# A change to a kernel

A Trainium2 kernel in raw Bass. Each change is traced through the code before it is run; then its result is given, and at the end why.

## The inputs

The reference program's inputs, by name, type and shape:

~~~text
x: float32 [32, 256, 256]
ctx_1024: float32 [32, 256, 256]
L0_xattn_Wq: float32 [256, 256]
L0_xattn_bq: float32 [256]
L0_xattn_Wk: float32 [256, 256]
L0_xattn_bk: float32 [256]
L0_xattn_Wv: float32 [256, 256]
L0_xattn_bv: float32 [256]
L0_xattn_Wo: float32 [256, 256]
L0_xattn_bo: float32 [256]
L0_ffn_P_w: float32 [64, 256]
L0_ffn_U1: float32 [12, 64]
L0_ffn_U2: float32 [12, 64]
L0_ffn_U3: float32 [12, 64]
L0_ffn_W1: float32 [12, 256, 256]
L0_ffn_W2: float32 [12, 256, 256]
L0_ffn_b2: float32 [12, 256]
L1_ffn_router_w: float32 [64, 256]
L1_ffn_w_gate: float32 [64, 256, 192]
L1_ffn_w_up: float32 [64, 256, 192]
L1_ffn_w_down: float32 [64, 192, 256]
L1_ffn_ws_gate_up: float32 [256, 384]
L1_ffn_ws_down: float32 [192, 256]
~~~

## The kernel

This version passes the check below. Parts that the changes do not touch are left out, as marked.

~~~python
from contextlib import ExitStack
import numpy as np
import concourse.bass as bass
from concourse import mybir
F32 = mybir.dt.float32
F32R = mybir.dt.float32r
BF16 = mybir.dt.bfloat16
U32 = mybir.dt.uint32
ALU = mybir.AluOpType
ACT = mybir.ActivationFunctionType
AX_X = mybir.AxisListType.X
P = 128
EPS = 1e-5
SENTINEL = -1.0e30
TAKEN = -3.0e30
EMPTIED = 4
class Queue:
    def __init__(self, engine):
        self.e, self.met = engine, {}
    def wait_ge(self, sem, value):
        if value > self.met.get(sem.name, 0):
            self.met[sem.name] = value
            self.e.wait_ge(sem, value)
class Steps:
    def __init__(self, sem):
        self.sem, self.n = sem, 0
    def up(self):
        self.n += 1
        return self.sem, 1
SUBS = 40
PLACES = {
# ... lines 32 to 39 left out
MIX = ((53.063, 54.25, 56.36, 56.586, 58.876, 59.074, 59.28, 59.675, 60.905, 61.588, 62.375, 63.353),
       (68.632, 70.778, 73.331, 73.951, 74.792, 77.507, 80.074, 83.518, 83.67, 83.94, 86.559, 88.123))
HALF = {"A": (-0.5, 9.5), "C": (99.5, 109.5)}
HALF_PLACES = {
# ... lines 44 to 56 left out
SCATTER = tuple(177.209 + 2.5 * i for i in range(16))
LAST = {2: {"d_swap": 178.6, "d_down": 180}, 1: {"d_up": 160, "d_swap": 166, "d_down": 168}}
LAST_SCATTER = {3: (166, 1.6), 2: (164.2, 1), 1: (164.2, 0.1)}
EMPTY = tuple(68 + 3.5 * i for i in range(16))
W_MIX = (-15, -13, -11, -9, -6, -3, 2, 4.5, 7, 8.5, 10, 12)
def pieces(NB, L, NE):
    halves = sorted((SUBS * b + HALF[kind][h], kind, b, h) for kind in "AC" for b in range(NB) for h in range(2))
    number = {u[1:]: i for i, u in enumerate(halves)}
    J = {}
# ... lines 66 to 69 left out
        for what, p in {**PLACES, **LAST.get(NB - b, {})}.items():
            piece = (what[:3], what[3], b) if what[:2] == "ln" else (what, b)
            placed.append((SUBS * b + p, piece))
        placed += [(SUBS * b + p, ("mix", b, n, e)) for n in range(2) for e, p in enumerate(MIX[n])]
        start, step = LAST_SCATTER.get(NB - b, (0, 0))
        placed += [(SUBS * b + (start + step * i if step else p), ("scatter", b, i)) for i, p in enumerate(SCATTER)]
        for kind in "AC":
            for h in range(2):
                job = (kind, b, J[kind, b], h, number[kind, b, h])
                for what, table in HALF_PLACES.items():
                    at = table[kind, h]
                    for i, p in enumerate(at):
                        placed.append((SUBS * b + HALF[kind][h] + p, (what, *job, i) if len(at) > 1 else (what, *job)))
    placed.sort(key=lambda v: v[0])
    yield from (piece for _, piece in placed)
    for e in range(NE + 2):
        if e < NE:
            yield ("e_turn", e)
        if e < NE and e % 2:
            yield ("e_same", e // 2)
        if 0 <= e - 1 < NE:
            yield ("e_gate", e - 1)
        if e >= 2:
            yield ("e_down", e - 2)
def build(nc, x_in, ctx_in, ctxT_in, wqT_in, wkvT_in, woT_in, qk_cols_in, bv_cols_in, bo_in, pw_in, uT_in,
          w1T_in, w2T_in, b2_in, wgu_in, wd_in, wsgu_in, wsd_in, out_pad):
    NB, S, D = x_in.shape
    T = NB * S
    TILES = S // P
    DT = D // P
    H, HD = 16, D // 16
    PAIRS = H // 2
    HP = PAIRS // 2
    ROWS = P // 2
    L = w1T_in.shape[1]
    KR = 3
    NE = wgu_in.shape[0]
    CAP = 128
    FH = wgu_in.shape[4]
    FC = FH // 2
    ROW = D + NE + 1
    SLOTS = NE * CAP
    NXB = 5
    NU = 4
    K1, K2 = 3 * HD, 3 * HD + 2
    HB, HQ = 32, 4
    TERMS = ((0, 0), (1, 0), (0, 1))
    QUERY_PARTS, KEY_PARTS = zip(*TERMS)
    order = list(pieces(NB, L, NE))
    slots_dram = nc.dram_tensor("expert_slots", (SLOTS, ROW), F32, kind="Internal").ap()
    ctx = ExitStack()
    with ctx:
        def sb(name, shape, dt=F32):
            return ctx.enter_context(nc.sbuf_tensor(name, list(shape), dt))
        def ps(name):
            return ctx.enter_context(nc.psum_tensor(name, [P, 512], F32))
        def sem(name):
            return ctx.enter_context(nc.semaphore(name))
        def sems(name, n):
            return [sem(f"{name}{i}") for i in range(n)]
        identr = sb("identr", (P, P), F32R)
        ident = identr[:, :].bitcast(F32)
        before = sb("before", (P, P), BF16)
# ... lines 133 to 138 left out
        number_mem = sb("numbers", (P, 4))
        token_no, spare_row, id_step, id_flag = (number_mem[:, i:i + 1] for i in range(4))
# ... lines 141 to 157 left out
        X = [x_mem[:, i] for i in range(NXB)]
# ... lines 159 to 216 left out
        NS = len(stage)
        empty_rows = row[0][:, 0, :]
        NW, NX, NY, NID = 5, 8, 6, 8
        WGU = 2 * DT * FH
# ... lines 221 to 225 left out
        down_mem = [t[0:FC, 0:2 * D].rearrange("p (a d) -> p a d", a=2) for t in down_flat]
        erow = [t[:, :, :].rearrange("p n s -> p (n s)")[:, i * ROW:(i + 1) * ROW].bitcast(F32)
                for t in q_st for i in range(3)][0:NX]
        eid = [sidx[0][:, 0, i:i + 1] for i in range(NID)]
        exT = [t[:, i, :].rearrange("p (a t) -> p a t", a=DT) for t in xhat for i in range(2)]
        ehid = [router_mem[0:FC, 1, :, i * P:(i + 1) * P] for i in range(2)]
        ey = [X[i // 2][:, i % 2, :] for i in range(NY)]
        same = [hid[:, i, 0:P] for i in range(2)]
        misc = ps("misc")
        mixp_mem, first, second = (ctx.enter_context(nc.psum_tensor(n, [P, 2, 512], F32)) for n in ("mixp", "first", "second"))
        mixp, bank1, bank2 = ([mem[:, k, :] for k in range(2)] for mem in (mixp_mem, first, second))
        attn_out = ps("attn_out")
        gates = misc[:, :].rearrange("p (t n) -> p t n", t=TILES)[:, :, NE:NE + FH]
        q_dram = nc.dram_tensor("q_parts", (2 * NB, D, 3, S), F32, kind="Internal").ap()
        k_dram = nc.dram_tensor("k_parts", (2, NB, D, 3, S), F32, kind="Internal").ap()
        c_w, c_init, c_add = sem("weights_in"), sem("slots_init"), sem("combine")
        c_stage = sems("stage_in", NS)
        c_x = sems("x_in", 2)
        c_ctxT, c_ctx = sem("ctxT_in"), sem("ctx_in")
        c_q, c_k, c_kc = sem("q_parts_out"), sem("k_parts_out"), sem("ctx_parts_out")
        c_spread = sems("spread_in", 3)
        c_m = sems("max_rows", 2)
        c_out = sems("out_store", 2)
        c_scat = sems("dispatch", 2)
        c_gu, c_down = sems("gate_up_in", NW), sems("down_in", NW)
        c_er = sems("expert_rows", NX)
        p_const = sem("pool_const")
        p_c, p_v, p_xc, p_mask = (sem(f"pool_{n}") for n in ("ctx_lo", "v", "xc", "mask"))
        p_pow = {k: sem(f"pool_pow{k}") for k in "ARCD"}
        a_id, a_g, a_w, a_b = sem("act_ident"), sem("act_g"), sem("act_w"), sem("act_b")
        a_c, a_qt, a_k, a_q, a_v, a_ot, a_rt, a_ht, a_dt, a_ex = (
# ... lines 257 to 264 left out
        t_same, t_dup = sem("pe_same"), sem("pe_dup")
        t_s1, t_mx, t_s2, t_av, t_out = (sem(f"pe_{n}") for n in ("s1", "mx", "s2", "av", "out"))
        v_zero, v_g, v_w, v_bo, v_b = (sem(f"dve_{n}") for n in ("zero", "g", "w", "bo", "b"))
        v_seq = sem("dve_seq")
# ... lines 269 to 272 left out
        v_ld, v_mask, v_row, v_cnt, v_idx, v_h1, v_h2, v_xd, v_id, v_eh, v_ey = (
            sem(f"dve_{n}") for n in ("ldiff", "mask", "row", "cnt", "idx", "h1", "h2", "xd", "id", "eh", "ey"))
        v_same = sem("dve_same")
# ... lines 276 to 283 left out
        FIRST = len(kv_srcs)
        CHUNKS = len(chunks)
        HALVES = 4 * NB
        def q_parts_of(J):
            return sum(2 if kind == "A" else 1 for (kind, _), j in job_J.items() if j <= J)
        def in_mixp(b, kind, j):
            return kind == "C" and b == NB - 1 and j % 2 == 1
        def out_rows(b):
            return out_pad[b * S:(b + 1) * S, :].rearrange("(t p) d -> p t d", p=P)
        def x_count(b):
            return 16 * (b // 2 + 1)
        def twice(v):
            return v.rearrange("(a d) -> a d", a=1).broadcast_to([2, D])
        def row_block(buf, k, r0, rows):
            return buf[ROWS * k + r0:ROWS * k + r0 + rows, :, :].bitcast(F32)
        def heads_of(src, h, k):
            return src[h * P:(h + 1) * P, :, :].rearrange("(n k r) m s -> k (r m) n s", k=2, r=HD)[k]
        def sync_program(sp):
            sp.e.dma_start(b_raw, twice(bo_in)).then_inc(c_w, 16)
            for dst, src in ((qk_cols[:, :, :], qk_cols_in), (bv_cols[:, :, :], bv_cols_in),
                             (b2_raw, b2_in), (pw[:, :], pw_in), (uT[:, :], uT_in),
                             (wsgu[:, :, :], wsgu_in), (wsd[:, :, :], wsd_in)):
                sp.e.dma_start(dst, src).then_inc(c_w, 16)
            def store_parts(dst, parts, which, sem_):
                for m, i in enumerate(which):
                    sp.e.dma_start(dst[:, m, :].rearrange("(c p) s -> p c s", p=P), parts[i][:, :, :].bitcast(F32)).then_inc(
                        sem_, 16)
# ... lines 311 to 313 left out
            for what, *a in order:
# ... lines 315 to 322 left out
                elif what == "load_ctx":
                    b, = a
                    sp.wait_ge(p_c, b)
                    sp.wait_ge(p_v, min(NB, max(0, b - 3)))
                    sp.e.dma_start(ctxT[:, :, :], ctxT_in[b].rearrange("(a p) s -> p a s", p=P)).then_inc(c_ctxT, 16)
                elif what == "load_v":
# ... lines 329 to 341 left out
                elif what in ("store_A", "store_C"):
                    b, = a
                    J = job_J[what[-1], b]
# ... lines 345 to 371 left out
                elif what == "empty":
                    n = a[0] * EMPTIED
                    sp.wait_ge(p_const, 1)
                    sp.e.dma_start(slots[:, n:n + EMPTIED, :],
                                   empty_rows.unsqueeze(1).broadcast_to([P, EMPTIED, ROW])).then_inc(c_init, 16)
                    if n + EMPTIED == NE:
                        for i in range(2):
                            sp.e.dma_start(out_pad[T + i * P:T + (i + 1) * P, :], empty_rows[:, 0:D]).then_inc(c_init, 16)
                elif what == "e_turn":
                    e, = a
                    if e == 0:
                        sp.wait_ge(t_av, 2 * HALVES)
                        sp.wait_ge(v_w, CHUNKS)
                        def load_expert(n):
                            sp.e.dma_start(ewgu[n], wgu_in[n]).then_inc(c_gu[n], 16)
                            sp.e.dma_start(down_mem[n], wd_in[n]).then_inc(c_down[n], 16)
# ... lines 388 to 393 left out
                        for s_ in c_scat:
                            sp.wait_ge(s_, 128 * NB)
                        for n in range(NX):
                            sp.e.dma_start(erow[n], slots_dram[n * CAP:(n + 1) * CAP, :]).then_inc(c_er[n], 16)
                            if n == 2:
                                for s_ in c_out:
                                    sp.wait_ge(s_, 16 * (NB // 2))
                                load_expert(3)
                                load_expert(4)
                elif what == "e_gate":
                    e = a[0] + NW
                    if e < NE:
                        sp.wait_ge(t_eg, e - NW + 1)
                        sp.e.dma_start(ewgu[e % NW], wgu_in[e]).then_inc(c_gu[e % NW], 16)
                elif what == "e_down":
                    e = a[0] + NW
                    if e < NE:
                        sp.wait_ge(t_ed, e - NW + 1)
                        sp.e.dma_start(down_mem[e % NW], wd_in[e]).then_inc(c_down[e % NW], 16)
                    e = a[0] + NX
                    if e < NE:
                        sp.wait_ge(v_ey, e - NX + 1)
                        sp.wait_ge(v_id, 2 * ((e - NX) // 2 + 1))
                        sp.e.dma_start(erow[e % NX], slots_dram[e * CAP:(e + 1) * CAP, :]).then_inc(c_er[e % NX], 16)
            sp.wait_ge(c_add, 16 * NE)
            sp.wait_ge(c_init, 16 * (NE // EMPTIED + 2))
        def gpsimd_program(pool):
            own = Steps(sem("pool_own"))
            ident0 = hid[:, 0, 0:P]
            pool.e.memset(ident0, 0.0).then_inc(*own.up())
            pool.wait_ge(own.sem, own.n)
            pool.e.affine_select(out=ident0, in_=ident0, compare_op=ALU.not_equal, fill=1.0, base=0,
                                 pattern=[[-1, P]], channel_multiplier=1).then_inc(p_id, 1)
            pool.e.memset(before[:, :], 1.0).then_inc(*own.up())
            pool.wait_ge(own.sem, own.n)
            pool.e.affine_select(out=before[:, :], in_=before[:, :], compare_op=ALU.is_ge, fill=0.0, base=-1,
                                 pattern=[[1, P]], channel_multiplier=-1).then_inc(*own.up())
            pool.e.memset(ones_bf[:, :], 1.0).then_inc(*own.up())
            pool.e.memset(minus_half[:, :], -0.5).then_inc(*own.up())
            pool.e.iota(token_no, [[0, 1]], base=0, channel_multiplier=1,
                        allow_small_or_imprecise_dtypes=True).then_inc(*own.up())
            pool.e.memset(empty_rows, 0.0).then_inc(*own.up())
            pool.e.iota(expert_end[:, :], [[-CAP, NE]], base=SLOTS, channel_multiplier=0,
                        allow_small_or_imprecise_dtypes=True).then_inc(*own.up())
            pool.wait_ge(own.sem, own.n)
            pool.e.tensor_scalar(spare_row, token_no, float(T + P), None, ALU.add).then_inc(*own.up())
            pool.e.tensor_scalar(empty_rows[:, ROW - 1:ROW], token_no, float(T), None, ALU.add).then_inc(p_const, 1)
            pool.e.memset(low_rows[:, :], -1.0).then_inc(*own.up())
            pool.e.memset(b_rows[:, :].bitcast(F32), 0.0).then_inc(*own.up())
# ... lines 443 to 460 left out
            for what, *a in order:
# ... lines 462 to 481 left out
                elif what == "c_done":
# ... lines 483 to 485 left out
                    pool.e.tensor_tensor(X[b % NXB][:, :, :], X[b % NXB][:, :, :], ctx_o[:, :, :],
                                         ALU.add).then_inc(p_xc, 1)
                elif what == "d_top":
                    b, = a
                    pool.wait_ge(v_mask, b + 1)
                    pool.wait_ge(t_pos, b)
                    pool.e.tensor_copy(pmask_bf[:, :, :], pmask[:, :, :]).then_inc(p_mask, 1)
                elif what == "s1":
                    begun = 4 * a[4] + a[5] + 1
                elif what == "scatter":
                    b, i = a
                    t, k = divmod(i, 8)
                    pool.wait_ge(v_idx, b + 1)
                    pool.wait_ge(v_row, b + 1)
                    pool.wait_ge(v_norm["D"], 2 * b + 2)
                    pool.wait_ge(c_init, 16 * (NE // EMPTIED + 2))
                    pool.wait_ge(t_s1, begun)
                    pool.e.indirect_dma_start(
                        out=slots_dram, out_offset=bass.IndirectOffsetOnAxis(ap=sidx[b % 2][:, t, k:k + 1], axis=0),
                        in_=row[b % 2][:, t, :], in_offset=None, bounds_check=SLOTS - 1,
                        oob_is_err=False).then_inc(c_scat[b % 2], 16)
                elif what == "e_down" and a[0] % 2:
                    pair = a[0] // 2
                    pool.wait_ge(c_out[0], 16 * (NB // 2))
                    pool.wait_ge(c_out[1], 16 * (NB // 2))
                    pool.wait_ge(c_init, 16 * (NE // EMPTIED + 2))
                    pool.wait_ge(v_id, 2 * (pair + 1))
                    pool.wait_ge(c_add, 32 * pair)
                    for e in (2 * pair, 2 * pair + 1):
                        pool.wait_ge(v_ey, e + 1)
                        pool.e.indirect_dma_start(
                            out=out_pad, out_offset=bass.IndirectOffsetOnAxis(ap=eid[e % NID], axis=0), in_=ey[e % NY],
                            in_offset=None, bounds_check=T + 2 * P - 1, oob_is_err=True, compute_op=ALU.add).then_inc(
                                c_add, 16)
            pool.wait_ge(c_add, 16 * NE)
        def scalar_program(act):
            act.wait_ge(p_id, 1)
            act.e.copy(identr[:, :], hid[:, 0, 0:P]).then_inc(a_id, 1)
            act.wait_ge(c_w, 16 * 8)
            def split_hi(c):
                act.wait_ge(c_stage[c % NS], 16 * (c // NS + 1))
                act.e.copy(chunks[c][0][0], stage[c % NS][:, 0:chunks[c][2]]).then_inc(a_w, 1)
            def load_chunk(c):
                if c >= NS:
                    act.wait_ge(v_w, c - NS + 1)
                act.e.dma_start(stage[c % NS][:, 0:chunks[c][2]], chunks[c][1]).then_inc(c_stage[c % NS], 16)
            act.wait_ge(t_g, 1)
            act.e.copy(gT[0], misc[:, 0:DT * 64].rearrange("p (t n) -> p t n", t=DT)[:, :, 0:3 * L]).then_inc(a_g, 1)
            act.wait_ge(v_bo, 1)
            act.wait_ge(p_const, 2)
# ... lines 536 to 542 left out
            def hi(parts, sem_):
                act.e.copy(parts[0][:, :, :], misc[:, :].rearrange("p (a b) -> p a b", a=DT)).then_inc(sem_, 1)
            def hi_biased(parts, qk, sem_):
                for c in range(DT):
                    act.e.activation(parts[0][:, c, :], misc[:, c * S:(c + 1) * S], ACT.Identity,
                                     bias=qk_cols[:, qk, c:c + 1]).then_inc(sem_, 1)
            for what, *a in order:
# ... lines 550 to 560 left out
                elif what == "q_turn":
                    b, = a
                    act.wait_ge(t_qt, b + 1)
                    act.wait_ge(t_o, max(0, b - 1))
                    hi(a_parts, a_qt)
                elif what == "k_proj":
# ... lines 567 to 578 left out
                elif what in ("q_proj", "c_turn"):
                    b, = a
                    J = job_J["A" if what == "q_proj" else "C", b]
# ... lines 582 to 608 left out
                elif what == "s2":
                    kind, b, J, h, u, j = a
                    act.wait_ge(t_s2, 4 * u + j + 1)
                    act.wait_ge(t_av, max(0, 2 * (u - 1) + j // 2 + 1))
                    act.wait_ge(v_w, CHUNKS)
                    act.e.activation(exps[:, j % NU, :, :, :].rearrange("p k t s -> p (k t s)"),
                                     second[:, :, :].rearrange("p k s -> p (k s)"), ACT.Exp, scale=0.25).then_inc(a_e, 1)
                elif what == "av" and a[5] == 1:
# ... lines 617 to 619 left out
                    act.wait_ge(v_b, 1)
                    act.e.copy(out_sb[:, :, :].rearrange("p g s -> p (g s)"), attn_out[:, :]).then_inc(a_out, 1)
                elif what == "r_top":
                    b, = a
# ... lines 624 to 652 left out
                elif what == "e_turn":
# ... lines 654 to 657 left out
                    else:
                        act.wait_ge(t_q, HALVES // 2)
                        act.wait_ge(t_rt, NB)
                    act.e.copy(exT[e % 4], (misc, bank1[0])[e % 2][:, 0:D].rearrange("p (a t) -> p a t", a=DT)).then_inc(a_ex, 1)
                elif what == "e_gate":
                    e, = a
# ... lines 664 to 668 left out
        def vector_program(dve):
# ... lines 670 to 673 left out
            dve.e.memset(top3[:, :, :, KR:], SENTINEL).then_inc(*seq.up())
            dve.e.memset(attn_out[:, :], 0.0).then_inc(*seq.up())
            dve.wait_ge(v_seq, seq.n)
            dve.e.memset(seen_cnt[0][:, :], 0.0).then_inc(v_zero, 1)
# ... lines 678 to 681 left out
            dve.wait_ge(t_bo, 1)
            dve.e.tensor_tensor(b_raw, b_raw, mixp[0][0:2, 0:D], ALU.add).then_inc(v_bo, 1)
            dve.wait_ge(a_b, 1)
            dve.wait_ge(p_const, 2)
            dve.e.scalar_tensor_tensor(b_rows[0:2, :], b_rows[0:2, :].bitcast(F32), low_rows[0:2, :], b_raw,
                                       ALU.mult, ALU.add).then_inc(v_b, 1)
            dve.wait_ge(a_b, 2)
            dve.e.scalar_tensor_tensor(b2, b2.bitcast(F32), low_rows[B2, :], b2_raw, ALU.mult, ALU.add).then_inc(v_b, 1)
            def split_lo(c):
                dve.wait_ge(a_w, c + 1)
                dve.e.tensor_tensor(chunks[c][0][1], stage[c % NS][:, 0:chunks[c][2]], chunks[c][0][0].bitcast(F32),
                                    ALU.subtract).then_inc(v_w, 1)
            for c in range(FIRST):
                split_lo(c)
            def lo(parts, sem_):
                dve.e.tensor_tensor(parts[1][:, :, :], misc[:, :].rearrange("p (a b) -> p a b", a=DT),
                                    parts[0][:, :, :].bitcast(F32), ALU.subtract).then_inc(sem_, 1)
            def lo_biased(parts, qk, sem_):
                for c in range(DT):
                    dve.e.scalar_tensor_tensor(parts[1][:, c, :], misc[:, c * S:(c + 1) * S], qk_cols[:, qk, c:c + 1],
                                               parts[0][:, c, :].bitcast(F32), ALU.add, ALU.subtract).then_inc(sem_, 1)
            for what, *a in order:
# ... lines 704 to 775 left out
                elif what == "s1":
                    kind, b, J, h, u, j = a
                    dve.wait_ge(t_s1, 4 * u + j + 1)
                    dve.e.tensor_reduce(nm[u % 2][:, :, 2 * j:2 * j + 2].rearrange("p t k -> p k t"),
                                        (mixp_mem if in_mixp(b, kind, j) else first)[:, :, :].rearrange(
                                            "p k (t s) -> p k t s", t=TILES), AX_X, ALU.max,
                                        negate=True).then_inc(v_max, 1)
                elif what == "max_rows":
                    kind, b, J, h, u = a
                    v = nm[u % 2][:, :, :].rearrange("p t (n k) -> p t k n", k=2)
                    np_ = nmp[u % 2]
                    dve.wait_ge(v_max, 4 * u + 4)
                    dve.wait_ge(t_mx, max(0, u - 1))
                    dve.e.tensor_copy(np_[:, :, 0, :, :], v).then_inc(v_nm, 1)
                    dve.wait_ge(v_nm, 2 * u + 1)
                    dve.e.tensor_tensor(np_[:, :, 1, :, :], v, np_[:, :, 0, :, :].bitcast(F32),
                                        ALU.subtract).then_inc(v_nm, 1)
                elif what == "out_turn":
# ... lines 794 to 801 left out
                    dve.e.tensor_tensor(
                        ctx_o[:, :, h * P:(h + 1) * P].rearrange("p t (h r) -> p t h r", r=HD), o[:, :, :, 0:HD],
                        rsum[:, :, :].unsqueeze(3).broadcast_to([P, TILES, H // 2, HD]), ALU.mult).then_inc(v_co, 1)
                elif what == "o_proj":
                    b, = a
                    dve.wait_ge(t_o, b + 1)
                    dve.e.tensor_tensor(X[b % NXB][:, :, :], X[b % NXB][:, :, :], misc[:, :].rearrange(
                        "p (t d) -> p t d", t=TILES), ALU.add).then_inc(v_xo, 1)
                elif what == "r_z":
                    b, = a
                    dve.wait_ge(t_z, b + 1)
                    dve.wait_ge(v_C, b)
                    for t in range(TILES):
                        z = misc[:, t * P:t * P + 6 * L].rearrange("p (j s l) -> p s l j", j=2, s=3)
                        dve.e.tensor_reduce(zb[:, t, :, 0:L], z, AX_X, ALU.add).then_inc(v_z, 1)
                elif what == "r_top":
                    b, = a
                    dve.wait_ge(v_z, 2 * b + 2)
                    for t in range(TILES):
                        for s in range(3):
                            dve.e.max(top[:, t, s, :], zb[:, t, s, 0:L]).then_inc(*seq.up())
                    dve.wait_ge(v_seq, seq.n)
                    dve.e.tensor_copy(top3[:, :, :, 0:KR], top[:, :, :, 0:KR]).then_inc(*seq.up())
# ... lines 825 to 835 left out
                    dve.wait_ge(a_z, b + 1)
                    dve.e.tensor_tensor(zexp[:, :, :, :], zexp[:, :, :, :], zmask[:, :, :, :], ALU.mult).then_inc(*seq.up())
                    dve.wait_ge(v_seq, seq.n)
                    dve.e.tensor_reduce(zsum[:, :, :], zexp[:, :, :, :], AX_X, ALU.add).then_inc(*seq.up())
                    dve.wait_ge(v_seq, seq.n)
                    dve.e.reciprocal(zsum[:, :, :], zsum[:, :, :]).then_inc(*seq.up())
                    dve.wait_ge(v_seq, seq.n)
                    dve.e.tensor_tensor(Cw[b % 2][:, :, :, :], zexp[:, :, :, :],
                                        zsum[:, :, :].unsqueeze(3).broadcast_to([P, TILES, 3, L]),
                                        ALU.mult).then_inc(v_C, 1)
                    c3 = Cw[b % 2][:, :, 2, :]
                    dve.wait_ge(v_C, b + 1)
                    dve.wait_ge(t_c3, b)
                    dve.e.tensor_copy(c3_parts[:, :, 0:2, :], c3.unsqueeze(2).broadcast_to([P, TILES, 2, L])).then_inc(v_c3, 1)
                    dve.wait_ge(v_c3, 2 * b + 1)
                    dve.e.tensor_tensor(c3_parts[:, :, 2, :], c3, c3_parts[:, :, 0, :].bitcast(F32), ALU.subtract).then_inc(
                        v_c3, 1)
                elif what == "mix":
# ... lines 854 to 856 left out
                    for t in range(TILES):
# ... lines 858 to 860 left out
                        if n == 0 and l == 0:
                            dve.wait_ge(v_C, b + 1)
                            dve.wait_ge(t_ht, b)
                            dve.wait_ge(a_id, 1)
                            dve.e.tensor_scalar(acc, src, c, None, ALU.mult).then_inc(v_mix, 1)
                        else:
                            if l == 0:
                                dve.wait_ge(v_b2, 2 * b + t + 1)
                            else:
                                dve.wait_ge(v_mix, 2 * (q - 1) + t + 1)
                            dve.e.scalar_tensor_tensor(acc, src, c, acc, ALU.mult, ALU.add).then_inc(v_mix, 1)
                elif what == "b2":
                    b, = a
                    dve.wait_ge(t_b2, b + 1)
                    for t in range(TILES):
                        dve.e.tensor_tensor(X[b % NXB][:, t, :], X[b % NXB][:, t, :], misc[:, t * D:(t + 1) * D],
                                            ALU.add).then_inc(v_b2, 1)
                elif what == "d_logits":
                    b, = a
                    lg = misc[:, :].rearrange("p (t n) -> p t n", t=TILES)[:, :, 0:NE]
                    dve.wait_ge(t_lg, b + 1)
                    dve.wait_ge(v_idx, b)
                    dve.e.tensor_reduce(lmax[:, :], lg, AX_X, ALU.max).then_inc(*seq.up())
                    dve.wait_ge(v_seq, seq.n)
                    dve.e.tensor_tensor(prob[:, :, :], lg, lmax[:, :].unsqueeze(2).broadcast_to([P, TILES, NE]),
                                        ALU.subtract).then_inc(v_ld, 1)
                elif what == "d_top":
                    b, = a
                    dve.wait_ge(a_p, b + 1)
                    dve.e.tensor_reduce(psum_[:, :], prob[:, :, :], AX_X, ALU.add).then_inc(*seq.up())
                    dve.wait_ge(v_seq, seq.n)
                    dve.e.reciprocal(psum_[:, :], psum_[:, :]).then_inc(*seq.up())
                    dve.wait_ge(v_seq, seq.n)
                    dve.e.tensor_tensor(prob[:, :, :], prob[:, :, :], psum_[:, :].unsqueeze(2).broadcast_to(
                        [P, TILES, NE]), ALU.mult).then_inc(*seq.up())
                    dve.wait_ge(v_seq, seq.n)
                    for t in range(TILES):
                        dve.e.max(ptop[:, t, :], prob[:, t, :]).then_inc(*seq.up())
                    dve.wait_ge(v_seq, seq.n)
                    for t in range(TILES):
                        dve.e.match_replace(out=prep[:, t, :], in_to_replace=ptop[:, t, :], in_values=prob[:, t, :],
                                            imm_value=-1.0).then_inc(*seq.up())
                    dve.e.tensor_reduce(tsum[:, :], ptop[:, :, :], AX_X, ALU.add).then_inc(*seq.up())
                    dve.wait_ge(v_seq, seq.n)
                    dve.wait_ge(p_mask, b)
                    dve.e.tensor_scalar(pmask[:, :, :], prep[:, :, :], 0.0, None, ALU.is_lt).then_inc(v_mask, 1)
                    dve.e.reciprocal(tsum[:, :], tsum[:, :]).then_inc(*seq.up())
                    dve.wait_ge(v_seq, seq.n)
                    dve.e.tensor_tensor(prob[:, :, :], prob[:, :, :], tsum[:, :].unsqueeze(2).broadcast_to(
                        [P, TILES, NE]), ALU.mult).then_inc(*seq.up())
                    for t in range(TILES):
                        dve.e.tensor_scalar(row[b % 2][:, t, ROW - 1:ROW], token_no, float(b * S + t * P), None,
                                            ALU.add).then_inc(*seq.up())
                    dve.wait_ge(v_seq, seq.n)
                    dve.wait_ge(v_mask, b + 1)
                    dve.e.tensor_tensor(row[b % 2][:, :, D:D + NE], prob[:, :, :], pmask[:, :, :], ALU.mult).then_inc(v_row, 1)
                elif what == "d_pos":
                    b, = a
# ... lines 919 to 923 left out
                    dve.e.tensor_tensor(pos[:, :, :], misc[:, 0:2 * NE].rearrange("p (t n) -> p t n", t=TILES),
                                        old[:, :].unsqueeze(1).broadcast_to([P, TILES, NE]), ALU.add).then_inc(*seq.up())
                    dve.e.tensor_tensor(new[:, :], misc[:, 2 * NE:3 * NE], old[:, :], ALU.add).then_inc(v_cnt, 1)
                    dve.wait_ge(v_seq, seq.n)
                    dve.e.scalar_tensor_tensor(pmask[:, :, :], pos[:, :, :], float(CAP), pmask[:, :, :], ALU.is_lt,
                                               ALU.mult).then_inc(*seq.up())
                    dve.e.tensor_tensor(sval[:, :, :], expert_end[:, :].unsqueeze(1).broadcast_to([P, TILES, NE]),
                                        pos[:, :, :], ALU.subtract).then_inc(*seq.up())
                    dve.wait_ge(v_seq, seq.n)
                    dve.e.tensor_tensor(sval[:, :, :], sval[:, :, :], pmask[:, :, :], ALU.mult).then_inc(*seq.up())
                    dve.wait_ge(v_seq, seq.n)
                    for t in range(TILES):
                        dve.e.max(stop8[:, t, :], sval[:, t, :]).then_inc(*seq.up())
                    dve.wait_ge(v_seq, seq.n)
                    dve.wait_ge(c_scat[b % 2], 256 * (b // 2))
                    dve.e.tensor_scalar(sidx[b % 2][:, :, :], stop8[:, :, :], -1.0, float(SLOTS), ALU.mult,
                                        ALU.add).then_inc(v_idx, 1)
                elif what == "d_up":
                    b, = a
                    up = bank1[0][:, 0:TILES * FH].rearrange("p (t f) -> p t f", t=TILES)
                    dve.wait_ge(a_th, b + 1)
                    dve.e.scalar_tensor_tensor(s_tok, s_tok, 1.0, gates, ALU.add, ALU.mult).then_inc(v_h1, 1)
                    dve.wait_ge(v_h1, b + 1)
                    dve.wait_ge(t_up, b + 1)
                    dve.e.scalar_tensor_tensor(s_tok, s_tok, 0.5, up, ALU.mult, ALU.mult).then_inc(v_h2, 1)
                elif what == "d_down":
                    b, = a
                    dve.wait_ge(t_dn, b + 1)
                    dve.e.tensor_tensor(X[b % NXB][:, :, :], X[b % NXB][:, :, :], misc[:, :].rearrange(
                        "p (t d) -> p t d", t=TILES), ALU.add).then_inc(v_xd, 1)
                elif what == "e_same":
                    pair, = a
                    low, high = 2 * pair, 2 * pair + 1
                    low_no, high_no = (erow[e % NX][:, ROW - 1:ROW] for e in (low, high))
                    dve.wait_ge(c_er[low % NX], 16 * (low // NX + 1))
                    dve.wait_ge(c_er[high % NX], 16 * (high // NX + 1))
                    dve.wait_ge(c_add, 32 * max(0, pair - NID // 2 + 1))
                    dve.e.tensor_copy(eid[high % NID], high_no).then_inc(v_id, 1)
                    dve.e.tensor_tensor(id_step, spare_row, low_no, ALU.subtract).then_inc(*seq.up())
                    dve.wait_ge(t_same, pair + 1)
                    dve.wait_ge(t_dup, pair - 1)
                    dve.wait_ge(t_ht, NB)
                    dve.e.tensor_scalar(same[pair % 2], attn_out[:, 0:P], low_no, None, ALU.is_equal).then_inc(v_same, 1)
                    dve.wait_ge(v_same, pair + 1)
                    dve.e.tensor_reduce(id_flag, same[pair % 2], AX_X, ALU.max).then_inc(*seq.up())
                    dve.wait_ge(v_seq, seq.n)
                    dve.e.scalar_tensor_tensor(eid[low % NID], id_step, id_flag, low_no, ALU.mult, ALU.add).then_inc(v_id, 1)
                elif what == "e_gate":
                    e, = a
                    v = mixp[e % 2][0:FC, :].rearrange("p (u f s) -> p u f s", u=2, f=2)
                    dve.wait_ge(a_silu, e + 1)
                    dve.e.tensor_tensor(ehid[e % 2], ehid[e % 2], v[:, 1], ALU.mult).then_inc(v_eh, 1)
                elif what == "e_down":
                    e, = a
                    y, w = bank2[e % 2][:, 0:D], erow[e % NX][:, D + e:D + e + 1]
                    dve.wait_ge(t_ed, e + 1)
                    if e >= NY:
                        dve.wait_ge(c_add, 32 * ((e - NY) // 2 + 1))
                    else:
                        dve.wait_ge(c_out[0], 16 * (NB // 2))
                        dve.wait_ge(c_out[1], 16 * (NB // 2))
                    if e % 2:
                        dve.e.tensor_scalar(ey[e % NY], y, w, None, ALU.mult).then_inc(*seq.up())
                        dve.wait_ge(v_seq, seq.n)
                        dve.wait_ge(t_dup, e // 2 + 1)
                        dve.e.tensor_tensor(ey[e % NY], ey[e % NY], bank1[1][:, 0:D], ALU.add).then_inc(v_ey, 1)
                    else:
                        dve.e.tensor_scalar(ey[e % NY], y, w, None, ALU.mult).then_inc(v_ey, 1)
        def tensor_program(pe):
            free = {"misc": [], "first": []}
            def claim(bank, *marks):
                for s_, v_ in free[bank]:
                    pe.wait_ge(s_, v_)
                free[bank] = marks
            def product3(out, left, right, sem_):
                n = 0
                for i, j in TERMS:
                    for dt in range(DT):
                        m = pe.e.matmul(out, left[i][dt], right[j][dt], start=(n == 0), stop=(n == 3 * DT - 1))
                        n += 1
                m.then_inc(sem_, 1)
            def by_dt(parts, *at):
                return [[w[:, dt, at[0]] if at else w[:, dt, :] for dt in range(DT)] for w in parts]
            def turn(src, bank, sem_):
                v = bank[:, :].rearrange("p (a b) -> p a b", a=DT)
                for t in range(TILES):
                    for dt in range(DT):
                        m = pe.e.transpose(v[:, dt, t * P:(t + 1) * P], src[:, t, dt * P:(dt + 1) * P], ident)
                m.then_inc(sem_, 1)
            pe.wait_ge(c_w, 16 * 8)
            for dt in range(DT):
                m = pe.e.matmul(misc[:, dt * 64:dt * 64 + 3 * L], pw[:, dt * P:(dt + 1) * P], uT[:, :], start=True,
# ... lines 1016 to 1024 left out
            for what, *a in order:
# ... lines 1026 to 1250 left out
                    pe.wait_ge(a_sT, b + 1)
                    for t in range(TILES):
                        for f in range(2):
                            m = pe.e.matmul(misc[:, t * D:(t + 1) * D], sT[:, f, t * P:(t + 1) * P], wsd[:, f, :],
                                            start=(f == 0), stop=(f == 1))
                    m.then_inc(t_dn, 1)
                elif what == "e_turn":
                    e, = a
                    claim(("misc", "first")[e % 2], (a_ex, e + 1))
                    pe.wait_ge(c_er[e % NX], 16 * (e // NX + 1))
                    for dt in range(DT):
                        m = pe.e.transpose((misc, bank1[0])[e % 2][:, dt * P:(dt + 1) * P],
                                           erow[e % NX][:, dt * P:(dt + 1) * P], ident)
                    m.then_inc(t_et, 1)
                elif what == "e_same":
                    pair, = a
                    high = 2 * pair + 1
                    pe.wait_ge(c_er[high % NX], 16 * (high // NX + 1))
                    pe.wait_ge(a_out, HALVES)
                    pe.wait_ge(v_same, pair)
                    pe.e.transpose(attn_out[:, 0:P], erow[high % NX][:, ROW - 1:ROW].broadcast_to([P, P]), ident).then_inc(
                        t_same, 1)
                elif what == "e_gate":
                    e, = a
                    pe.wait_ge(a_ex, e + 1)
                    pe.wait_ge(c_gu[e % NW], 16 * (e // NW + 1))
                    pe.wait_ge(v_eh, e - 1)
                    pe.wait_ge(v_mix, 4 * L * NB)
                    pe.wait_ge(v_max, 4 * HALVES)
                    for u in range(2):
                        for f in range(2):
                            j = 2 * u + f
                            for dt in range(DT):
                                m = pe.e.matmul(mixp[e % 2][0:FC, j * P:(j + 1) * P],
                                                ewgu[e % NW][:, u, dt, f * FC:(f + 1) * FC], exT[e % 4][:, dt, :],
                                                start=(dt == 0), stop=(dt == DT - 1))
                    m.then_inc(t_eg, 1)
                elif what == "e_down":
                    e, = a
                    pe.wait_ge(v_eh, e + 1)
                    pe.wait_ge(c_down[e % NW], 16 * (e // NW + 1))
                    pe.wait_ge(v_ey, e - 1)
                    pe.wait_ge(a_e, 4 * HALVES)
                    for f in range(2):
                        m = pe.e.matmul(bank2[e % 2][:, 0:D], ehid[e % 2][:, f, :], down_mem[e % NW][:, f, :],
                                        start=(f == 0), stop=(f == 1))
                    m.then_inc(t_ed, 1)
                    if e % 2:
                        pe.wait_ge(v_ey, e)
                        pe.wait_ge(v_same, e // 2 + 1)
                        pe.wait_ge(v_max, 4 * HALVES)
                        pe.e.matmul(bank1[1][:, 0:D], same[e // 2 % 2], ey[(e - 1) % NY], start=True, stop=True).then_inc(
                            t_dup, 1)
        p_id = sem("pool_ident")
        job_J = {(p[1], p[2]): p[3] for p in order if p[0] == "s1"}
        before_J_of = {}
        for J in job_J.values():
            before_J_of[J] = (sum(1 for (kind, _), j in job_J.items() if kind == "A" and j < J),
                              sum(1 for (kind, _), j in job_J.items() if kind == "C" and j < J))
        sync_program(Queue(nc.sync))
        gpsimd_program(Queue(nc.gpsimd))
        scalar_program(Queue(nc.scalar))
        vector_program(Queue(nc.vector))
        tensor_program(Queue(nc.tensor))
def kernel(**inputs):
    import concourse.bacc as bacc
    from concourse.bass_utils import run_bass_kernel_spmd
    a = {k: np.asarray(v) for k, v in inputs.items()}
    def split_rows(w):
        return np.ascontiguousarray(w.reshape(-1, P, w.shape[1]).transpose(1, 0, 2))
    def mixture_rows(w):
        n, o, i = w.shape
        return np.ascontiguousarray(w.transpose(0, 2, 1).reshape(n, i // P, P, o).transpose(2, 0, 1, 3))
    def expert_rows(w, p):
        w = w.reshape(w.shape[:-2] + (w.shape[-2] // p, p, w.shape[-1]))
        return np.ascontiguousarray(np.moveaxis(w, -2, 1))
    fc = a["L1_ffn_ws_down"].shape[0] // 2
    arrays = {
# ... lines 1329 to 1341 left out
        "b2": np.ascontiguousarray(np.tile(a["L0_ffn_b2"], (3, 1))),
# ... lines 1343 to 1348 left out
    args = [nc.dram_tensor("in_" + n, v.shape, mybir.dt.from_np(v.dtype), kind="ExternalInput").ap()
            for n, v in arrays.items()]
    nb, s, d = a["x"].shape
    out = nc.dram_tensor("out", (nb * s + 2 * P, d), F32, kind="ExternalOutput").ap()
# ... lines 1353 to 1356 left out
~~~

## The check

Each version is built for the chip and then run in the instruction-level simulator with its race detector on. The run must end, and the outputs must be finite and agree with the reference within bounds. A version can fail by a data race, a semaphore race, a deadlock, NaN or inf, wrong values, a read of memory that it has not written, or a refusal by the build. The simulator fills memory that was never written with NaN and refuses most reads of bytes that still belong to an earlier tile.

## Change 1, to the kernel above

~~~diff
--- before.py
+++ after.py
@@ -85,8 +85,8 @@
     for e in range(NE + 2):
         if e < NE:
             yield ("e_turn", e)
-        if e < NE and e % 2:
-            yield ("e_same", e // 2)
+        if 1 <= e < NE:
+            yield ("e_same", e)
         if 0 <= e - 1 < NE:
             yield ("e_gate", e - 1)
         if e >= 2:
@@ -238,7 +238,7 @@
         gates = misc[:, :].rearrange("p (t n) -> p t n", t=TILES)[:, :, NE:NE + FH]
         q_dram = nc.dram_tensor("q_parts", (2 * NB, D, 3, S), F32, kind="Internal").ap()
         k_dram = nc.dram_tensor("k_parts", (2, NB, D, 3, S), F32, kind="Internal").ap()
-        c_w, c_init, c_add = sem("weights_in"), sem("slots_init"), sem("combine")
+        c_w, c_init, c_add = sem("weights_in"), sem("slots_init"), sems("combine", 2)
         c_stage = sems("stage_in", NS)
         c_x = sems("x_in", 2)
         c_ctxT, c_ctx = sem("ctxT_in"), sem("ctx_in")
@@ -413,9 +413,10 @@
                     e = a[0] + NX
                     if e < NE:
                         sp.wait_ge(v_ey, e - NX + 1)
-                        sp.wait_ge(v_id, 2 * ((e - NX) // 2 + 1))
+                        sp.wait_ge(v_id, e - NX + 1)
                         sp.e.dma_start(erow[e % NX], slots_dram[e * CAP:(e + 1) * CAP, :]).then_inc(c_er[e % NX], 16)
-            sp.wait_ge(c_add, 16 * NE)
+            for s_ in c_add:
+                sp.wait_ge(s_, 8 * NE)
             sp.wait_ge(c_init, 16 * (NE // EMPTIED + 2))
         def gpsimd_program(pool):
             own = Steps(sem("pool_own"))
@@ -504,20 +505,18 @@
                         out=slots_dram, out_offset=bass.IndirectOffsetOnAxis(ap=sidx[b % 2][:, t, k:k + 1], axis=0),
                         in_=row[b % 2][:, t, :], in_offset=None, bounds_check=SLOTS - 1,
                         oob_is_err=False).then_inc(c_scat[b % 2], 16)
-                elif what == "e_down" and a[0] % 2:
-                    pair = a[0] // 2
+                elif what == "e_down":
+                    e, = a
                     pool.wait_ge(c_out[0], 16 * (NB // 2))
                     pool.wait_ge(c_out[1], 16 * (NB // 2))
-                    pool.wait_ge(c_init, 16 * (NE // EMPTIED + 2))
-                    pool.wait_ge(v_id, 2 * (pair + 1))
-                    pool.wait_ge(c_add, 32 * pair)
-                    for e in (2 * pair, 2 * pair + 1):
-                        pool.wait_ge(v_ey, e + 1)
-                        pool.e.indirect_dma_start(
-                            out=out_pad, out_offset=bass.IndirectOffsetOnAxis(ap=eid[e % NID], axis=0), in_=ey[e % NY],
-                            in_offset=None, bounds_check=T + 2 * P - 1, oob_is_err=True, compute_op=ALU.add).then_inc(
-                                c_add, 16)
-            pool.wait_ge(c_add, 16 * NE)
+                    pool.wait_ge(v_id, e + 1)
+                    pool.wait_ge(c_add[e % 2], 16 * (e // 2))
+                    pool.wait_ge(v_ey, e + 1)
+                    pool.e.indirect_dma_start(
+                        out=out_pad, out_offset=bass.IndirectOffsetOnAxis(ap=eid[e % NID], axis=0), in_=ey[e % NY],
+                        in_offset=None, bounds_check=T - 1, oob_is_err=False, compute_op=ALU.add).then_inc(c_add[e % 2], 16)
+            for s_ in c_add:
+                pool.wait_ge(s_, 8 * NE)
         def scalar_program(act):
             act.wait_ge(p_id, 1)
             act.e.copy(identr[:, :], hid[:, 0, 0:P]).then_inc(a_id, 1)
@@ -952,22 +951,25 @@
                     dve.e.tensor_tensor(X[b % NXB][:, :, :], X[b % NXB][:, :, :], misc[:, :].rearrange(
                         "p (t d) -> p t d", t=TILES), ALU.add).then_inc(v_xd, 1)
                 elif what == "e_same":
-                    pair, = a
-                    low, high = 2 * pair, 2 * pair + 1
-                    low_no, high_no = (erow[e % NX][:, ROW - 1:ROW] for e in (low, high))
-                    dve.wait_ge(c_er[low % NX], 16 * (low // NX + 1))
-                    dve.wait_ge(c_er[high % NX], 16 * (high // NX + 1))
-                    dve.wait_ge(c_add, 32 * max(0, pair - NID // 2 + 1))
-                    dve.e.tensor_copy(eid[high % NID], high_no).then_inc(v_id, 1)
+                    e, = a
+                    low_no, high_no = (erow[n % NX][:, ROW - 1:ROW] for n in (e - 1, e))
+                    dve.wait_ge(c_er[(e - 1) % NX], 16 * ((e - 1) // NX + 1))
+                    if e > NID:
+                        dve.wait_ge(c_add[(e - 1) % 2], 16 * ((e - 1 - NID) // 2 + 1))
+                    dve.wait_ge(v_id, e - 1)
                     dve.e.tensor_tensor(id_step, spare_row, low_no, ALU.subtract).then_inc(*seq.up())
-                    dve.wait_ge(t_same, pair + 1)
-                    dve.wait_ge(t_dup, pair - 1)
+                    dve.wait_ge(t_same, e)
+                    dve.wait_ge(t_dup, e - 2)
                     dve.wait_ge(t_ht, NB)
-                    dve.e.tensor_scalar(same[pair % 2], attn_out[:, 0:P], low_no, None, ALU.is_equal).then_inc(v_same, 1)
-                    dve.wait_ge(v_same, pair + 1)
-                    dve.e.tensor_reduce(id_flag, same[pair % 2], AX_X, ALU.max).then_inc(*seq.up())
-                    dve.wait_ge(v_seq, seq.n)
-                    dve.e.scalar_tensor_tensor(eid[low % NID], id_step, id_flag, low_no, ALU.mult, ALU.add).then_inc(v_id, 1)
+                    dve.e.tensor_scalar(same[e % 2], attn_out[:, 0:P], low_no, None, ALU.is_equal).then_inc(v_same, 1)
+                    dve.wait_ge(v_same, e)
+                    dve.e.tensor_reduce(id_flag, same[e % 2], AX_X, ALU.max).then_inc(*seq.up())
+                    dve.wait_ge(v_seq, seq.n)
+                    dve.e.scalar_tensor_tensor(eid[(e - 1) % NID], id_step, id_flag, low_no, ALU.mult, ALU.add).then_inc(v_id, 1)
+                    if e == NE - 1:
+                        dve.wait_ge(c_er[e % NX], 16 * (e // NX + 1))
+                        dve.wait_ge(c_add[e % 2], 16 * ((e - NID) // 2 + 1))
+                        dve.e.tensor_copy(eid[e % NID], high_no).then_inc(v_id, 1)
                 elif what == "e_gate":
                     e, = a
                     v = mixp[e % 2][0:FC, :].rearrange("p (u f s) -> p u f s", u=2, f=2)
@@ -978,14 +980,14 @@
                     y, w = bank2[e % 2][:, 0:D], erow[e % NX][:, D + e:D + e + 1]
                     dve.wait_ge(t_ed, e + 1)
                     if e >= NY:
-                        dve.wait_ge(c_add, 32 * ((e - NY) // 2 + 1))
+                        dve.wait_ge(c_add[e % 2], 16 * ((e - NY) // 2 + 1))
                     else:
                         dve.wait_ge(c_out[0], 16 * (NB // 2))
                         dve.wait_ge(c_out[1], 16 * (NB // 2))
-                    if e % 2:
+                    if e:
                         dve.e.tensor_scalar(ey[e % NY], y, w, None, ALU.mult).then_inc(*seq.up())
                         dve.wait_ge(v_seq, seq.n)
-                        dve.wait_ge(t_dup, e // 2 + 1)
+                        dve.wait_ge(t_dup, e)
                         dve.e.tensor_tensor(ey[e % NY], ey[e % NY], bank1[1][:, 0:D], ALU.add).then_inc(v_ey, 1)
                     else:
                         dve.e.tensor_scalar(ey[e % NY], y, w, None, ALU.mult).then_inc(v_ey, 1)
@@ -1263,12 +1265,11 @@
                                            erow[e % NX][:, dt * P:(dt + 1) * P], ident)
                     m.then_inc(t_et, 1)
                 elif what == "e_same":
-                    pair, = a
-                    high = 2 * pair + 1
-                    pe.wait_ge(c_er[high % NX], 16 * (high // NX + 1))
+                    e, = a
+                    pe.wait_ge(c_er[e % NX], 16 * (e // NX + 1))
                     pe.wait_ge(a_out, HALVES)
-                    pe.wait_ge(v_same, pair)
-                    pe.e.transpose(attn_out[:, 0:P], erow[high % NX][:, ROW - 1:ROW].broadcast_to([P, P]), ident).then_inc(
+                    pe.wait_ge(v_same, e - 1)
+                    pe.e.transpose(attn_out[:, 0:P], erow[e % NX][:, ROW - 1:ROW].broadcast_to([P, P]), ident).then_inc(
                         t_same, 1)
                 elif what == "e_gate":
                     e, = a
@@ -1295,11 +1296,11 @@
                         m = pe.e.matmul(bank2[e % 2][:, 0:D], ehid[e % 2][:, f, :], down_mem[e % NW][:, f, :],
                                         start=(f == 0), stop=(f == 1))
                     m.then_inc(t_ed, 1)
-                    if e % 2:
+                    if e:
                         pe.wait_ge(v_ey, e)
-                        pe.wait_ge(v_same, e // 2 + 1)
+                        pe.wait_ge(v_same, e)
                         pe.wait_ge(v_max, 4 * HALVES)
-                        pe.e.matmul(bank1[1][:, 0:D], same[e // 2 % 2], ey[(e - 1) % NY], start=True, stop=True).then_inc(
+                        pe.e.matmul(bank1[1][:, 0:D], same[e % 2], ey[(e - 1) % NY], start=True, stop=True).then_inc(
                             t_dup, 1)
         p_id = sem("pool_ident")
         job_J = {(p[1], p[2]): p[3] for p in order if p[0] == "s1"}
~~~

### Trace

1. The diff, hunk by hunk.
 - `pieces`: `e_same` is yielded for every e from 1 to NE-1 and carries e, not a pair.
 - Semaphores: `c_add` becomes two, `combine0` and `combine1`.
 - Sync: the `erow` reload waits `v_id` at e-NX+1; the tail waits both sums at 8*NE.
 - Pool: one accumulating DMA per `e_down`, on `c_add[e % 2]`, bound T-1 with `oob_is_err=False`; the `c_init` wait goes.
 - DVE `e_same`: works on (e-1, e), writes `eid[(e-1) % NID]`; the last trip also copies `eid[NE-1]`.
 - DVE `e_down`: every e>0 adds `bank1[1]`.
 - PE `e_same` and `e_down`: a transpose into `attn_out` for every e≥1, and a duplicate matmul for every e>0.

2. Arithmetic of the chain. `attn_out[p,j]` holds expert e's token number j in every row, and `same[e % 2]` compares it with `low_no` of e-1. The matmul puts `ey[e-1]` row p at row j of expert e when the tokens match. The flag sends row p of e-1 to `id_step + low_no` = `spare_row` = T+P+p, beyond T-1, so it is dropped. A token in experts 3, 4 and 5 accumulates 3 into 4, then 4 (already summed) into 5, and only 5 is stored. That is one complete sum. A token in 3 and 5 only is stored twice, by two DMAs. Empty slots carry T+p, also beyond T-1, and they need no store. The values are right provided the stores are ordered.

3. Can two stores that touch one row overlap? DMA e waits `c_add[e % 2], 16 * (e // 2)`. For e=0 and e=1 this is 0; e=2 waits 16 on `combine0` (DMA 0); e=7 waits 48 on `combine1` (DMAs 1, 3, 5). So only e-1 can be in flight beside e, and DMA e-1 has had every row shared with e redirected. Pool waits `v_id, e + 1`, so the redirect is done first. DMA e-3 finished before e-1 was issued. The Trainium skill's DMA page says that accumulates to the same bytes need a completion wait, since another write landing in between is lost; here the rows in flight are disjoint, so that warning is met.

4. Are the two semaphores unambiguous? Each has at most one DMA in flight, since the next on it is issued only after the earlier full 16. A partial count cannot borrow from a later DMA, the hazard the DMA page describes for a shared semaphore. The end is 16*(NE/2) = 8*NE each, with NE even: the earlier code paired every expert. Out-of-bounds rows do not lose the increment on the existing evidence: dispatch drops over-capacity rows with the same option, and sync waits `128 * NB` on each dispatch semaphore, the full count.

5. `v_id` counts. `e_same(1)` writes `eid[0]`, count 1; `e_same(5)` writes `eid[4]`, count 5; `e_same(NE-1)` writes `eid[NE-2]`, count NE-1, then the copy brings NE. Pool's e+1 always names the write of `eid[e]`. The reused slot: `e_same(9)` rewrites `eid[0]` and waits `c_add[0]` at 16*((9-1-8)//2+1) = 16, DMA 0. `e_same(8)` writes `eid[7]` for the first time. The last copy waits for DMA NE-9. The `sidx` bytes behind `eid` are free because sync waited for all dispatches before loading the rows, and DVE waits on `c_er` of e-1.

6. The removed DVE wait on high's `c_er`: does any read lose it? `high_no` is now read by DVE only in the last copy, which restores the wait. The compare reads `attn_out` after `t_same`, and PE waited on that `c_er`. Closed.

7. Is `erow` reloaded early? Loading e=8 overwrites `erow[0]` after `v_ey`≥1 and `v_id`≥1. DVE's reads of expert 0 as low all lie at or before the instruction that sets `v_id` to 1; the weight read precedes `v_ey` 1. For e=9, expert 1 was also the transpose source in `e_same(1)`; `t_same` 1 was waited by DVE before `v_same` 1. In the middle, e=13 waits 6 and 6 for expert 5, whose last reader as low is `e_same(6)`. These are sufficient.

8. Scratch reuse on DVE, where the Vector page says program order alone is no protection for a dependent read. `dve.wait_ge(v_id, e - 1)` stands before `id_step` is rewritten, so the previous reader of step and flag is done. `same[e % 2]` was last read by the reduce of e-2, waited through `v_seq`, and by the matmul of e-2, waited as `t_dup, e - 2`. The new reduce follows `v_same, e`; the last op follows `v_seq`, which includes both step and flag.

9. PSUM banks. PE's transpose e into `attn_out` waits `v_same, e - 1`, the last DVE read. The duplicate matmul into `bank1[1]` waits `v_ey, e`, which follows DVE's addition for e-1. At e=1 `v_ey` 1 means `ey[0]` is written, and `v_max` frees the bank from the attention phase. `bank2[e % 2]` keeps `v_ey, e - 1`. No two engines meet in a bank.

10. `ey` slots. DVE writes `ey[6 % 6]` after `c_add[0]` 16, DMA 0; e=7 waits `c_add[1]` 16, DMA 1; e=11 waits 48, DMA 5. PE's matmul for e-5 also read the slot; DVE waited `t_dup` e-5 when it ran `e_down(e-5)`. Within one trip the scale is waited through `v_seq` before the in-place add. Closed.

11. Could the tighter order deadlock? DVE at `e_same(n)` waits for `t_dup` n-2, which PE issues in the same trip n. PE reaches it through `e_turn(n)`, `e_same(n)` needing `v_same` n-1, `e_gate(n-1)` needing `a_ex` n and `v_eh` n-2, then `e_down(n-2)` needing `v_eh` n-1, `v_ey` n-2 and `v_same` n-2. DVE supplied `v_eh` n-1 at `e_gate(n-2)` in trip n-1, and `v_ey` n-2 at `e_down(n-3)` in trip n-1. All lie behind the blocked instruction. Run with n=3: `t_dup` 1 needs `v_ey` 1, `v_same` 1 and `v_eh` 2, all from trip 2 or earlier. With n=1 and 2 the wait is absent. ACT's `e_turn` and `e_gate` bodies are partly left out; none of the altered waits visibly depends on them further.

12. The slot waits back to Pool: `e_same(9)` needs DMA 0, which needs `v_ey` 1 and `v_id` 1; `e_down(6)` needs DMA 0 too. Besides `c_out` and the earlier DMAs on `c_add[e % 2]`, Pool's DMA e needs only counts DVE reaches by `e_same(e+1)` and `e_down(e)`. At the tail, the last copy needs DMA NE-9, long available. The removed `c_init` wait repeats one that Pool performed before its scatters, and `Queue` would have skipped it.

13. Forecast. The riskiest access is the accumulating DMA e beside e-1; it closes by `eid[(e-1) % NID]` being redirected before `v_id` and by `pool.wait_ge(c_add[e % 2], 16 * (e // 2))`. No fault survives the printed lines, so a pass is expected, with small doubt over the hidden lines.

Verdict before the run: it passes the check (chance of passing: 88 in 100).

### Result

The version passed the check. It also gave the right result on a Trainium2 chip.

## Why change 1 passed

A near version failed with a data race:

~~~text
RaceCondition: Single-core race (core 0)
WRITE(numbers) without proper synchronization with prior op READ(numbers) which is DVE instruction #5469, but this WRITE is only synchronized with DVE instructions through #5468.
Prior Instruction I-20533 : DVE TensorScalarPtr wait:S[dve_seq]>=1799 out=[dt.uint32@sidx0_set:[[16, 128], [1, 1]]] in=[dt.float32@numbers_set+2:[[4, 128], [1, 1]], dt.float32@numbers_set+3:[[4, 128], [1, 1]], dt.float32@qst0_set+320:[[1024, 128], [1, 1]]] op0=AluOpType.mult reverse0=False op1=AluOpType.add reverse1=False apply_transpose=False is_tensor_scalar_addr=False is_scalar_tensor_tensor=True is_tensor_tensor_scan=False negate_second_output=False  update:S[dve_id]++1
[cut]
~~~

From that version to this one:

~~~diff
--- before.py
+++ after.py
@@ -957,4 +957,5 @@
                     if e > NID:
                         dve.wait_ge(c_add[(e - 1) % 2], 16 * ((e - 1 - NID) // 2 + 1))
+                    dve.wait_ge(v_id, e - 1)
                     dve.e.tensor_tensor(id_step, spare_row, low_no, ALU.subtract).then_inc(*seq.up())
                     dve.wait_ge(t_same, e)
~~~

The easiest place to break was the scratch column `id_step`. Each `e_same` rewrites it, while the previous one still reads it in the `scalar_tensor_tensor` that writes `eid[(e - 1) % NID]`. That reader increments only `v_id`, after the last `v_seq` wait of its block. `dve.wait_ge(v_id, e - 1)` makes the rewrite wait for exactly that reader.

The near version lacks only this line. Its message has a write to `numbers` ordered only through #5468, while #5469, the reader with `update:S[dve_id]++1`, is uncovered. The reader writes `sidx0` at offset 0 and reads `qst0` at +320, so it is likely `e_same(1)`, with the rewrite in `e_same(2)`. Between them DVE has only `e_gate(0)`, which awaits nothing after the reader. From `e_same(4)` on, the `v_seq` wait in an earlier `e_down` also covers it.

The old kernel ran `e_same` every second trip. Before its second block, `e_down(0)` waited `t_ed`, which PE raises after `v_eh` 1, issued after the reader. With one block per trip that cover is gone for the first blocks.

The rule comes from the message: DVE program order alone does not count as ordering. The Trainium skill's Vector page measures stale same-engine reads after writes; it gives no case of a write after a read. The near version on a chip: not run.

The trace in hindsight. The forecast was right. Step 8 decided it: it names `dve.wait_ge(v_id, e - 1)` and the reader that the line protects. Step 13 put the greatest risk at the accumulating DMAs instead, but the near version broke at step 8's place.

One small slip, in step 12: "Pool's DMA e needs only counts DVE reaches by `e_same(e+1)`" fails for e = NE-1. No `e_same(NE)` is yielded; `v_id` reaches NE through the `tensor_copy` in `e_same(NE-1)`, as step 5 says. The other counts recheck, among them 48 for DMAs 1, 3 and 5, and expert 13 reloading slot 5.

Step 11 touched ACT bodies that are partly left out; the run settles that no deadlock arises, and the chip gave the right result.

To carry over. When a change makes a block run more often, check every scratch column it rewrites on the same engine: find the last reader in the previous run of the block and the wait or explicit drain that covers that reader, above all in the first trips.
